# A change to a kernel

A Trainium2 kernel in raw Bass. Each change is traced through the code before it is run; then its result is given, and at the end why.

## The inputs

From the reference program:

~~~python
kernel_name = 'mk_adj_preln_d2_adj_r2_103d2d'
_drawn_inputs = setup_inputs
def setup_inputs(seed: int=0):
    np.random.seed(seed)
    _w = jnp.asarray
    def _rec_inputs():
        import jax
        import jax.numpy as jnp
        _gk = jax.random.key(seed)
        x = -0.000929 + 1 * jax.random.normal(jax.random.fold_in(_gk, 1), (4096, 128), jnp.float32)
        _w = (1.0 + jnp.arange(4096, dtype=jnp.float32)) ** (-0.5)
        _w = _w / _w.mean()
        _pij = jnp.clip(0.000976562 * _w[:, None] * _w[None, :], 0.0, 1.0)
        _a = jax.random.uniform(jax.random.fold_in(_gk, 2), (4096, 4096)) < _pij
        _a = jnp.logical_or(_a, jnp.eye(4096, dtype=bool))
        _af = _a.astype(jnp.float32)
        adj = _af
        return (x, adj)
    x, adj = _rec_inputs()
    def _L0_gnn_setup():
        import jax, jax.numpy as jnp
        import numpy as np
        N = 4096
        D = 128
        EDGE_P = 0.005
        key = jax.random.key(seed)
        kx, ka, kb = jax.random.split(key, 3)
        x = jax.random.normal(kx, (N, D), dtype=jnp.float32)
        adj = (jax.random.uniform(ka, (N, N)) < EDGE_P).astype(jnp.float32)
        adj = jnp.maximum(adj, jnp.eye(N, dtype=jnp.float32))
        beta = jax.random.uniform(kb, (1,), dtype=jnp.float32)
        return {'x': x, 'adj': adj, 'beta': beta}
    _L0_gnn_all = _L0_gnn_setup()
    _L0_gnn_in = {k: v for k, v in _L0_gnn_all.items() if k in ('beta',)}
    del _L0_gnn_all
    def _L1_gnn_setup():
        import jax, jax.numpy as jnp
        import numpy as np
        key = jax.random.key(seed)
        k1, k2, k3, k4 = jax.random.split(key, 4)
        n, in_dim, out_dim = (8192, 128, 128)
        h = jax.random.normal(k1, (n, in_dim), dtype=jnp.float32)
        adj = jax.random.uniform(k2, (n, n), dtype=jnp.float32)
        W_self = jax.random.normal(k3, (in_dim, out_dim), dtype=jnp.float32) * (1.0 / np.sqrt(in_dim))
        W_neigh = jax.random.normal(k4, (in_dim, out_dim), dtype=jnp.float32) * (1.0 / np.sqrt(in_dim))
        return {'h': h, 'adj': adj, 'W_self': W_self, 'W_neigh': W_neigh}
    _L1_gnn_all = _L1_gnn_setup()
    _L1_gnn_in = {k: v for k, v in _L1_gnn_all.items() if k in ('W_self', 'W_neigh')}
    del _L1_gnn_all
    return {'x': x, 'adj': adj, 'L0_gnn_beta': _L0_gnn_in['beta'], 'L1_gnn_W_self': _L1_gnn_in['W_self'], 'L1_gnn_W_neigh': _L1_gnn_in['W_neigh']}
def setup_inputs(seed=0):
    import zlib
    import numpy as np
    out = dict(_drawn_inputs(seed))
    spreads = {}
    factors = {}
    for name, (base, spread) in spreads.items():
        noise = np.random.default_rng([zlib.crc32(name.encode()), seed]).standard_normal(out[name].shape)
        drawn = base * np.exp(spread * noise) if base else spread * noise
        out[name] = jnp.asarray(drawn.astype(out[name].dtype))
    for name, factor in factors.items():
        out[name] = (out[name] * factor).astype(out[name].dtype)
    return out
~~~

## The kernel

This version passes the check below. Parts that the changes do not touch are left out, as marked.

~~~python
import concourse.bass as bass
from concourse import mybir
from contextlib import ExitStack
def gnn_program(nc, x_in, adj_in, beta_in, w_self_in, w_neigh_in, out):
    fp32, fp16, fp8 = mybir.dt.float32, mybir.dt.float16, mybir.dt.float8e4
    u8, i32 = mybir.dt.uint8, mybir.dt.int32
    ALU, ACT = mybir.AluOpType, mybir.ActivationFunctionType
    N, D = x_in.shape
    P = 128
    T = N // P
    ROWS = 512
    TPS = ROWS // P
    NS = N // ROWS
    PAIR, _, _ = pair_order(N)
    NP = len(PAIR)
    FAR = [k for k in range(NP) if PAIR[k][2]]
# ... lines 17 to 31 stand in the diff
    EPS = 1e-5
    EPS_COS = 1e-7
    PLAIN = 2.01
# ... lines 35 to 37 left out
    TW = 2 * D + 1
    XP = 4
    TX = T // XP
# ... lines 41 to 45 left out
    with ctx:
        def sb(name, shape, dt):
            return ctx.enter_context(nc.sbuf_tensor(name, shape, dt))
        def sem(name):
            return ctx.enter_context(nc.semaphore(name))
        adj_tb = sb("adj_t", [P, NS * T * ROWS], u8)
        x_sb = sb("x_sb", [P, T * AW], fp32)
        table = sb("table", [P, T * TW], fp16)
        unit_t = sb("unit_t", [P, 2 * N], fp16)
        stage = sb("stage", [P, 4 * TILE], fp32)
        word = sb("word", [P, 2 * TILE], fp32)
# ... lines 57 to 66 stand in the diff
        word16, near16, far16 = [b[:, :].bitcast(fp16) for b in (word, near, far)]
        room = [0] * NS
        def early(g, count):
            at = g * T * ROWS + 8 * ROWS + room[g]
            room[g] += 4 * count
            assert room[g] <= (T - 8) * ROWS
            return adj_t[:, at:at + 4 * count].bitcast(fp32)
# ... lines 74 to 84 left out
            return half[:, (a - lo) * D:(b - lo) * D]
        def by_tile(ap):
            return ap.rearrange("p (t d) -> p t d", d=D)
# ... lines 88 to 105 stand in the diff
        beta = small[:, 0:1]
        beta_s = small[:, 1:2]
        exp_scale = small[:, 2:3]
# ... lines 109 to 113 left out
        den_s = small[:, 16:20]
        rden = small[:, 20:24]
# ... lines 116 to 124 left out
        x_v3 = x_sb[:, :].rearrange("p (t a) -> p t a", a=AW)
        def x_row(t):
            return x_sb[:, t * AW:t * AW + D]
        def unit_hi(t, tiles):
            at = t // TPS * 2 * ROWS + t % TPS * P
            return unit_t[:, at:at + tiles * P]
        def unit_lo(t, tiles):
            at = t // TPS * 2 * ROWS + ROWS + t % TPS * P
            return unit_t[:, at:at + tiles * P]
        def h2_rows(a, b):
            return unit_t[:, :].bitcast(fp32)[:, a * D:b * D]
        def near_adj(k):
            s, p, _ = PAIR[k]
            at = (s * T + 2 * p) * ROWS
            return slice(at, at + TILE)
        def far_adj(k, flat):
            s, p, _ = PAIR[k]
            g = p * 2 // TPS
# ... lines 143 to 154 stand in the diff
            return table[:, t * TW + lo:t * TW + hi]
        tab_v = table[:, :].rearrange("p (t w) -> p t w", w=TW)
        def acc_bank(s, b):
            return (2 if s == NS - 1 else 0) + b
        def acc(s, t, lo=0, hi=D + 1):
            return ps[:, acc_bank(s, t // 2), (t % 2) * AW + lo:(t % 2) * AW + hi]
        FAR_ACC, TURN = 2, 3
        def far_acc(c, lo=0, hi=D + 1):
            return ps[:, FAR_ACC, c * AW + lo:c * AW + hi]
        def denominators(s):
            b = acc_bank(s, 0)
            return ps[:, b:b + 2, 0:2 * AW].rearrange("p b (h a) -> p b h a", h=2)[:, :, :, D]
        def two_rows(bank):
# ... lines 168 to 175 left out
        def half(buffer16, k, c, t, part, tiles=1):
# ... lines 177 to 179 left out
        HIGH, LOW = 1, 0
# ... lines 181 to 184 left out
        s_w = sem("weights_loaded")
# ... lines 186 to 209 left out
        s_adjd = sem("near_adj_ready")
        s_adjt_p = sem("far_adj_by_gpsimd")
        s_adjt_a = sem("far_adj_by_scalar")
        s_scores = sem("score_chunk_ready")
        s_exp = sem("exp_chunk_ready")
        s_elo = sem("word_chunk_ready")
# ... lines 216 to 220 left out
        s_spill = sem("far_rows_added")
        s_evac = sem("acc_bank_evacuated")
        s_var2 = sem("variance2_ready")
# ... lines 224 to 232 stand in the diff
        s_inv = sem("inverse_norms_loaded")
        s_inv_eps = sem("scaled_inverse_norms_ready")
# ... lines 235 to 245 stand in the diff
        def _(sp):
# ... lines 247 to 255 stand in the diff
                s = PAIR[k][0]
                if k >= 2:
                    sp.wait_ge(s_adjd, k - 1)
                sp.dma_start(stage[:, k % 2 * TILE:(k % 2 + 1) * TILE], adj_in[tile]).then_inc(s_near_in[k % 2], 16)
                tile += 1
                if PAIR[k][2]:
                    m = FAR_BEFORE[k]
                    if m >= 2:
                        sp.wait_ge(far_sem(m), m // 2)
                    sp.dma_start(stage[:, (2 + m % 2) * TILE:(3 + m % 2) * TILE], adj_in[tile]).then_inc(s_far_in[m % 2], 16)
                    tile += 1
# ... lines 267 to 282 stand in the diff
        def _(pool):
            pool.memset(c_scale, HS).then_inc(s_first, 1)
            pool.memset(c_minus, -1.0).then_inc(s_first, 1)
            pool.memset(neg_half, -0.5).then_inc(s_first, 1)
            pool.memset(ident, 0.0).then_inc(s_ident, 1)
            pool.memset(ones_w, 1.0).then_inc(s_ident, 1)
            pool.memset(no_edge[:, D:D + 1], N * TINY).then_inc(s_first, 1)
            pool.memset(tab_v[:, :, 2 * D:TW], 1.0).then_inc(s_first, 1)
            pool.wait_ge(s_ident, 2)
            pool.affine_select(out=ident, in_=ident, compare_op=ALU.not_equal, fill=1.0, base=0,
                               pattern=[[-1, P]], channel_multiplier=1).then_inc(s_ident, 1)
# ... lines 294 to 299 left out
            def inverse_std(i):
                part = slice(i * TX, (i + 1) * TX)
                pool.wait_ge(s_var, i + 1)
                pool.tensor_tensor(rstd[:, part], var_e[:, part], neg_half, ALU.pow).then_inc(s_rstd, 1)
            def inverse_norm(i):
                part = slice(i * TX, (i + 1) * TX)
                pool.wait_ge(s_norm2, i + 1)
                pool.tensor_tensor(rnorm[:, part], norm2_g[:, part], neg_half, ALU.pow).then_inc(s_rnorm, 1)
# ... lines 308 to 311 left out
            def convert(k):
                slot = k % 2
                pool.wait_ge(s_near_in[slot], (k // 2 + 1) * 16)
                pool.tensor_scalar(adj_tb[:, near_adj(k)], stage[:, slot * TILE:(slot + 1) * TILE], FP8_ONE, 0.0,
                                   ALU.mult, ALU.add).then_inc(s_adjd, 1)
            def mask_near(k):
                pool.wait_ge(s_elo, 2 * (k + 1))
                pool.wait_ge(s_adjd, k + 1)
                if k >= 2:
                    pool.wait_ge(s_pvd, k - 1)
                pool.tensor_tensor(ring(near, k), ring(word, k), adj_t[:, near_adj(k)], ALU.mult).then_inc(s_near, 1)
# ... lines 323 to 327 left out
            def convert_far(k):
                m = FAR_BEFORE[k]
                pool.wait_ge(s_far_in[0], (m // 2 + 1) * 16)
                if m == FAR_BEFORE[FIRST[2]]:
                    pool.wait_ge(s_tab, NS)
                    pool.wait_ge(s_mean, 1)
                pool.tensor_scalar(far_adj(k, adj_tb), stage[:, 2 * TILE:3 * TILE].rearrange("p (t c) -> p t c", t=TPS),
                                   FP8_ONE, 0.0, ALU.mult, ALU.add).then_inc(s_adjt_p, 1)
# ... lines 336 to 349 left out
            pool.tensor_scalar(small_norm[0:1, :], least_all[0:1, :], -PLAIN * HS * HS, None, ALU.is_gt
                               ).then_inc(s_flag, 1)
            inverse_norm(3)
            units(7)
# ... lines 354 to 364 stand in the diff
                pool.wait_ge(s_var2, TPS * (s + 1))
                if s >= 2:
                    pool.wait_ge(s_h2, (s - 1) * TPS)
                pool.tensor_scalar(var, mv2(s)[:, :, 1], 1.0, EPS, ALU.mult, ALU.add).then_inc(s_pool2, 1)
# ... lines 369 to 371 left out
                pool.tensor_tensor(var, var, c_scale, ALU.mult).then_inc(s_pool2, 1)
                pool.wait_ge(s_pool2, at + 3)
                pool.tensor_tensor(mean, mv2(s)[:, :, 0], var, ALU.mult).then_inc(s_pool2, 1)
                pool.wait_ge(s_pool2, at + 4)
                pool.tensor_tensor(mean, mean, c_minus, ALU.mult).then_inc(s_rs2, 1)
            for k in range(NP):
# ... lines 378 to 380 left out
                    low_parts(k // 2)
                if k + LEAD < NP:
                    convert(k + LEAD)
# ... lines 384 to 403 stand in the diff
            def unit_high(g):
                act.wait_ge(s_tp, g + 1)
                act.activation(unit_hi(g * TPS, TPS), ps[:, transpose_bank(g), :], ACT.Copy).then_inc(s_uhi, 1)
            for i in range(XP):
                act.wait_ge(s_scales, i + 1)
                for t in range(i * TX, (i + 1) * TX):
                    act.activation(h_rows(t, t + 1), x_row(t), ACT.Relu, bias=bias_h[:, t:t + 1], scale=scale_h[:, t:t + 1]
# ... lines 411 to 416 left out
            for t in range(3 * TPS, 4 * TPS):
                act.activation(u_rows(t, t + 1), h_rows(t, t + 1), ACT.Copy, scale=rnorm_s[:, t:t + 1]).then_inc(s_unit_a, 1)
            def table_high(g):
                a, b = g * TPS, (g + 1) * TPS
                act.activation(tab_v[:, a:b, D:2 * D], by_tile(h_rows(a, b)), ACT.Copy).then_inc(s_hh, 1)
            act.wait_ge(s_flag, 1)
            any_small = act.value_load(small_norm[0:1, :], min_val=0, max_val=1)
            def convert(k):
                m = FAR_BEFORE[k]
                act.wait_ge(s_far_in[1], (m // 2 + 1) * 16)
                if m == FAR_BEFORE[FIRST[2]] + 1:
                    act.wait_ge(s_tab, NS)
                    act.wait_ge(s_mean, 1)
                act.activation(far_adj(k, adj_tb), stage[:, 3 * TILE:4 * TILE].rearrange("p (t c) -> p t c", t=TPS),
                               ACT.Copy, scale=float(FP8_ONE)).then_inc(s_adjt_a, 1)
# ... lines 432 to 436 left out
            def exps(k, general):
# ... lines 438 to 443 left out
                for c in range(2):
# ... lines 445 to 447 left out
                    act.activation(half(word16, k, c, 0, HIGH, TPS), score(k, c), ACT.Exp, bias=exp_bias, scale=exp_scale)
                    act.activation(score(k, c), score(k, c), ACT.Exp, bias=exp_bias, scale=exp_scale).then_inc(s_exp, 1)
            def second_h(s, a=0, b=TPS):
                act.wait_ge(s_rs2, s + 1)
                for i in range(a, b):
# ... lines 453 to 462 stand in the diff
                    if k == 1:
                        unit_high(2)
                    if k % 2 == 0 and 3 <= k // 2 + 1 < NS:
                        unit_high(k // 2 + 1)
                    if k == 0 or k % 2 == 1 and (k + 1) // 2 < NS:
# ... lines 468 to 479 stand in the diff
                act.wait_ge(s_rnorm, XP)
                act.dma_start(inv_row.rearrange("(t p) -> p t", p=P), rnorm, allow_slow_non_contiguous=True
# ... lines 482 to 503 stand in the diff
            def then(ins):
                steps[0] += 1
                ins.then_inc(s_step, 1)
                dve.wait_ge(s_step, steps[0])
            mv_v = mv.rearrange("p (t c) -> p t c", c=2)
            no_edge_two = no_edge[:, 0:D + 1].unsqueeze(1).broadcast_to([P, 2, D + 1])
            def variances(i):
                dve.wait_ge(s_x[i], 16)
                for t in range(i * TX, (i + 1) * TX):
                    last = dve.bn_stats(stats[:, t * 6:(t + 1) * 6], x_row(t))
                then(last)
                for t in range(i * TX, (i + 1) * TX):
                    last = dve.bn_aggr(mv[:, t * 2:(t + 1) * 2], stats[:, t * 6:(t + 1) * 6])
                then(last)
                dve.tensor_scalar(var_e[:, i * TX:(i + 1) * TX], mv_v[:, i * TX:(i + 1) * TX, 1], EPS, None,
                                  ALU.add).then_inc(s_var, 1)
            def scales(i):
                part = slice(i * TX, (i + 1) * TX)
                dve.wait_ge(s_rstd, i + 1)
                then(dve.tensor_scalar(scale_h[:, part], rstd[:, part], HS, None, ALU.mult))
                dve.scalar_tensor_tensor(bias_h[:, part], mv_v[:, part, 0], -1.0, scale_h[:, part],
                                         ALU.mult, ALU.mult).then_inc(s_scales, 1)
            def norms(i):
                part = slice(i * TX, (i + 1) * TX)
                for t in range(i * TX, (i + 1) * TX):
                    dve.wait_ge(s_h, t + 1)
                    last = dve.tensor_tensor_reduce(
                        out=u_rows(t, t + 1), in0=h_rows(t, t + 1), in1=h_rows(t, t + 1),
                        scale=1.0, scalar=0.0, op0=ALU.mult, op1=ALU.add, accum_out=norm2[:, t:t + 1])
                then(last)
                dve.tensor_scalar(norm2_g[:, part], norm2[:, part], 1e-20, None, ALU.max).then_inc(s_norm2, 1)
            def units(g):
                dve.wait_ge(s_rnorm, g * TPS // TX + 1)
                for t in range(g * TPS, (g + 1) * TPS):
                    dve.tensor_scalar(u_rows(t, t + 1), h_rows(t, t + 1), rnorm[:, t:t + 1], HS,
                                      ALU.mult, ALU.mult).then_inc(s_unit, 1)
# ... lines 540 to 580 left out
            def new_rows(s):
# ... lines 582 to 584 left out
                for b in range(2):
                    rows = x_v3[:, s * TPS + 2 * b:s * TPS + 2 * b + 2, 0:D + 1]
                    total = two_rows(acc_bank(s, b))
                    last = dve.tensor_tensor(total, total, no_edge_two if s == 0 else rows, ALU.add)
# ... lines 589 to 592 left out
                for t in range(TPS):
                    ins = dve.scalar_tensor_tensor(x_row(s * TPS + t), acc(s, t, 0, D), rden[:, t:t + 1],
                                                   x_again[:, t * D:(t + 1) * D], ALU.mult, ALU.add)
                    if t % 2 == 1:
                        ins.then_inc(s_evac, 1)
            def row_stats(s):
                dve.wait_ge(s_evac, 2 * (s + 1))
                for t in range(TPS):
                    done = step_of(dve.bn_stats(stats2[:, 6 * t:6 * (t + 1)], x_row(s * TPS + t)))
                return done
            def row_moments(s, done):
                dve.wait_ge(s_step, done)
# ... lines 605 to 608 left out
            def scale_scores(k, c):
# ... lines 610 to 613 left out
                dve.tensor_scalar(f, f, inv_eps[:, 2 * p + c:2 * p + c + 1], 1.0, ALU.mult, ALU.add).then_inc(s_factor, 1)
# ... lines 615 to 619 left out
                dve.tensor_tensor(score(k, c), score(k, c), f, ALU.mult).then_inc(s_scaled, 1)
            def low_part(k, c):
                dve.wait_ge(s_exp, 2 * k + c + 1)
                dve.tensor_tensor(half(word16, k, c, 0, LOW, TPS), score(k, c), half(word16, k, c, 0, HIGH, TPS), ALU.subtract
                                  ).then_inc(s_elo, 1)
            def mask_far(k):
# ... lines 626 to 630 left out
                dve.tensor_tensor(
                    ring(far, m).rearrange("p (c t n) -> p c t n", c=2, t=TPS),
                    ps[:, TURN:TURN + 2, :].rearrange("p c (t n) -> p c t n", t=TPS),
                    far_adj(k, adj_t).rearrange("p t (c n) -> p c t n", c=2), ALU.mult).then_inc(s_far, 1)
            def spill(k):
                s, p, _ = PAIR[k]
                rows = x_v3[:, 2 * p:2 * p + 2, 0:D + 1]
                dve.wait_ge(s_pvt, FAR_BEFORE[k] + 1)
                if s == 0:
                    dve.tensor_tensor(rows, two_rows(FAR_ACC), no_edge_two, ALU.add).then_inc(s_spill, 1)
                else:
# ... lines 642 to 647 stand in the diff
                        scale_scores(k, 0)
                        scale_scores(k, 1)
                    low_part(k, 0)
                    low_part(k, 1)
                unit_low(2)
                for k in range(NP):
                    s, at = PAIR[k][0], k - FIRST[PAIR[k][0]]
                    if s >= 1 and at == 0:
                        new_rows(s - 1)
                    if s >= 1 and at == 1:
                        done = row_stats(s - 1)
                        if s == NS - 1:
                            row_moments(s - 1, done)
                    if s >= 1 and at == 2:
                        row_moments(s - 1, done)
                    if k + 2 < NP:
# ... lines 664 to 669 left out
                    if k + 1 < NP and PAIR[k + 1][2]:
                        mask_far(k + 1)
                    if k + 2 < NP:
# ... lines 673 to 678 stand in the diff
            began = steps[0]
            with dve.If(any_small < 1):
                attention(False)
            steps[0] = began
            with dve.If(any_small > 0):
                dve.wait_ge(s_rnorm, XP)
# ... lines 685 to 737 stand in the diff
            def ring_free(*item):
                at = AT[item]
                if at >= 3:
# ... lines 741 to 746 stand in the diff
                if g in (0, 7):
                    pe.wait_ge(s_unit_p, TPS if g == 0 else 2 * TPS)
                elif g == 3:
# ... lines 750 to 752 left out
                ring_free("unit", g)
                for t in range(TPS):
                    last = pe.transpose(ps[:, transpose_bank(g), t * P:(t + 1) * P], u_rows(g * TPS + t, g * TPS + t + 1), ident)
                last.then_inc(s_tp, 1)
            def score_product(k, c, i):
# ... lines 758 to 762 left out
                j = unit_lo(2 * p + c, 1) if i == 0 else unit_hi(2 * p + c, 1)
                rows = unit_lo(s * TPS, TPS) if i == 1 else unit_hi(s * TPS, TPS)
                ins = pe.matmul(score(k, c), j, rows, start=i == 0, stop=i == 2)
                if i == 2:
                    ins.then_inc(s_scores, 1)
            def turn(k, c, t):
                m = FAR_BEFORE[k]
                if c == 0 and t == 0 and m >= 1:
                    pe.wait_ge(s_far, m)
                if t == 0:
                    pe.wait_ge(s_elo, 2 * k + c + 1)
# ... lines 774 to 779 stand in the diff
                        score_product(k, c, i)
            def turns(k):
                for c in range(2):
                    for t in range(TPS):
                        turn(k, c, t)
            def attend_far(k):
# ... lines 786 to 790 left out
                for c in range(2):
                    for t in range(TPS):
                        rows = s * TPS + t
                        high, low = half(far16, m, c, t, HIGH), half(far16, m, c, t, LOW)
                        pe.matmul(far_acc(c), high, tab(rows, D, TW), start=c == 0 and t == 0, stop=False,
                                  skip_group_check=True)
                        pe.matmul(far_acc(c, 0, D), high, tab(rows, 0, D), start=False, stop=False, skip_group_check=True)
                        last = pe.matmul(far_acc(c), low, tab(rows, D, TW), start=False, stop=t == TPS - 1,
                                         skip_group_check=True)
                last.then_inc(s_pvt, 1)
            def attend_near(k):
# ... lines 802 to 805 left out
                if first and s == NS - 1:
                    pe.wait_ge(s_spill, NT)
                    pe.wait_ge(s_far, NT)
                elif first and s >= 1:
                    pe.wait_ge(s_evac, 2 * s)
                pe.wait_ge(s_near, k + 1)
                for c in range(2):
                    for t in range(TPS):
                        rows = 2 * p + c
                        high, low = half(near16, k, c, t, HIGH), half(near16, k, c, t, LOW)
                        pe.matmul(acc(s, t), high, tab(rows, D, TW), start=first and c == 0 and t % 2 == 0, stop=False,
                                  skip_group_check=True)
                        pe.matmul(acc(s, t, 0, D), high, tab(rows, 0, D), start=False, stop=False, skip_group_check=True)
                        last = pe.matmul(acc(s, t), low, tab(rows, D, TW), start=False, stop=end and c == 1,
                                         skip_group_check=True)
                last.then_inc(s_pvd, 1)
            def sum_of_h(a, b):
                for t in range(a, b):
                    pe.wait_ge(s_h, t + 1)
                    last = pe.matmul(ps[:, 1, 0:D], ones_w, h_rows(t, t + 1), start=t == 0, stop=t == T - 1)
                if b == T:
                    last.then_inc(s_hsum, 1)
# ... lines 828 to 836 left out
            pe.wait_ge(s_mean, 1)
            for k in range(NP):
                if k + 2 < NP:
# ... lines 840 to 845 stand in the diff
                    attend_near(k)
                if k + 1 < NP and PAIR[k + 1][2]:
# ... lines 848 to 964 stand in the diff
    for s in range(steps):
        own, later = [2 * s, 2 * s + 1], [*range(2 * s + 2, pairs)]
        at = 0 if s == 0 else min(2, len(later) - 1) if later else 0
        mine = own + later if s == 0 or not later else later[:at] + own[:1] + later[at:at + 1] + own[1:] + later[at + 1:]
        order += [(s, p, p // 2 > s) for p in mine]
    return order, steps, pairs
def packed(adj):
# ... lines 972 to 977 left out
    tiles = []
    for s, p, both in order:
# ... lines 980 to 1000 left out
~~~

## The check

Each version is built for the chip and then run in the instruction-level simulator with its race detector on. The run must end, and the outputs must be finite and agree with the reference within bounds. A version can fail by a data race, a semaphore race, a deadlock, NaN or inf, wrong values, a read of memory that it has not written, or a refusal by the build. The simulator fills memory that was never written with NaN and refuses most reads of bytes that still belong to an earlier tile.

## Change 1, to the kernel above

~~~diff
--- before.py
+++ after.py
@@ -17,15 +17,24 @@
     NT = len(FAR)
     FAR_BEFORE = [sum(m < k for m in FAR) for k in range(NP + 1)]
     FIRST = [min(k for k in range(NP) if PAIR[k][0] == s) for s in range(NS)] + [NP]
+    EARLY = NS - 3
     RING = [("unit", 0), ("unit", 1), ("score", 0, 0), ("score", 0, 1), ("score", 1, 0), ("score", 1, 1), ("unit", 2)]
     for k in range(2, NP):
         RING += [("score", k, 0), ("score", k, 1)]
         if k % 2 == 0 and 3 <= k // 2 + 1 < NS:
             RING += [("unit", k // 2 + 1)]
+        for g in range(EARLY):
+            at = k - 2 - (FIRST[g + 1] + 8)
+            if at == 0:
+                RING += [("h2", g)]
+            if at in (1, 2):
+                RING += [("product", g, at - 1)]
+    RING += [("product", EARLY - 1, 1)]
     AT = {item: i for i, item in enumerate(RING)}
     TILE = 2 * ROWS
     AW = 130
     WS = 32.0
+    TS = 16.0
     HS = 256.0
     E_BITS = 14
     LN2 = 0.6931471805599453
@@ -57,10 +66,10 @@
         near = sb("near", [P, 2 * TILE], fp32)
         far = sb("far", [P, 2 * TILE], fp32)
         x_again = sb("x_again", [P, ROWS], fp32)
+        w_parts = sb("w_parts", [P, 4 * D], fp16)
         ident = sb("ident", [P, P], fp32)[:, :]
         inv_eps = sb("inv_eps", [P, T], fp32)[:, :]
         small = sb("small", [P, 92], fp32)
-        spare = sb("spare", [P, 512], fp32)
         no_edge = sb("no_edge", [P, AW], fp32)
         ps = ctx.enter_context(nc.psum_tensor("ps", [P, 8, 512], fp32))
         adj_t = adj_tb[:, :].bitcast(fp8)
@@ -88,18 +97,8 @@
         neg_half = small[:, 32:40]
         c_scale = small[:, 40:44]
         c_minus = small[:, 44:48]
-        room2 = [0]
-        def late(count, dt):
-            size = count * (2 if dt == fp16 else 4) // 4
-            ap = stage[:, room2[0]:room2[0] + size]
-            room2[0] += size
-            return ap if dt == fp32 else ap.bitcast(dt)
-        w_in = late(2 * D, fp32)
-        w_hi, w_lo = late(2 * D, fp16), late(2 * D, fp16)
-        ident2 = late(P, fp16)
-        neigh = late(ROWS, fp32)
-        neigh_p = late(2 * ROWS, fp16)
-        parts_t = late(4 * ROWS, fp16)
+        w_in = x_again[:, 0:2 * D]
+        w_hi, w_lo = w_parts[:, 0:2 * D], w_parts[:, 2 * D:4 * D]
         least = small[:, 9:10]
         least_all = small[:, 10:11]
         small_norm = small[:, 11:12].bitcast(i32)
@@ -143,12 +142,18 @@
             at = (g * T + s * TPS) * ROWS
             block = flat[:, at:at + TPS * ROWS].rearrange("p (t c) -> p t c", c=ROWS)
             return block[:, :, (p * 2 % TPS) * P:(p * 2 % TPS + 2) * P]
-        def agg_bank(g):
-            return 4 * ((g + 1) % 2)
-        def post_bank(g):
-            return agg_bank(g) if g < NS - 1 else agg_bank(g + 1)
-        def out_bank(g, t):
-            return post_bank(g) + (3 if g == NS - 1 and t == TPS - 1 else 2)
+        def agg_bank(g, t):
+            return t // 2 * 4 + g % 2 * 2 + t % 2
+        def counts(g, t):
+            return ps[:, agg_bank(g, t):agg_bank(g, t) + 2, 2 * D]
+        def late_bank(i):
+            return 6 + i % 2
+        def h2_bank(s):
+            return 5 + AT["h2", s] % 3 if s < EARLY else late_bank(3 * (s - EARLY))
+        def product_bank(s, i):
+            return 5 + AT["product", s, i] % 3 if s < EARLY else late_bank(3 * (s - EARLY) + 1 + i)
+        def products_of(s, i, which):
+            return ps[:, product_bank(s, i), :].rearrange("p (t w d) -> p t w d", t=2, w=2)[:, :, which, :]
         def transpose_bank(g):
             return 5 + AT["unit", g] % 3
         def tab(t, lo=0, hi=TW):
@@ -224,9 +229,13 @@
         s_pool2 = sem("pool_step2")
         s_rs2 = sem("scales2_ready")
         s_h2 = sem("h2_ready")
+        s_h2_t = sem("h2_transposed")
+        s_h2_hi = sem("h2_high_ready")
+        s_h2_lo = sem("h2_low_ready")
+        s_prod = sem("h2_multiplied")
         s_hh2 = sem("table2_high_ready")
+        s_own = sem("own_product_added")
         s_tab2 = sem("table2_ready")
-        s_ident2 = sem("ident2_ready")
         s_least = sem("least_norm_ready")
         s_flag = sem("small_norm_known")
         s_inv_stored = sem("inverse_norms_stored")
@@ -235,11 +244,7 @@
         s_factor = sem("factor_step")
         s_scaled = sem("score_chunk_scaled")
         s_agg = sem("agg_ready")
-        s_neigh = sem("neigh_ready")
         s_wsplit = sem("weights_split")
-        s_post_t = sem("post_transposed")
-        s_post_c = sem("post_copied")
-        s_post_m = sem("post_multiplied")
         s_res = sem("result_ready")
         block = ctx.enter_context(nc.Block())
         @block.sync
@@ -247,9 +252,13 @@
             sp.dma_start(beta, beta_in.partition_broadcast(P)).then_inc(s_beta, 16)
             for i in range(XP):
                 sp.dma_start(x_v3[:, TX * i:TX * (i + 1), 0:D], x_v[:, TX * i:TX * (i + 1), :]).then_inc(s_x[i], 16)
+            sp.dma_start(w_in[:, 0:D], w_neigh_in).then_inc(s_w, 16)
+            sp.dma_start(w_in[:, D:2 * D], w_self_in).then_inc(s_w, 16)
             def load_x_again(s):
                 if s >= 1:
                     sp.wait_ge(s_evac, 2 * s)
+                else:
+                    sp.wait_ge(s_wsplit, 1)
                 sp.dma_start(by_tile(x_again[:, :]), x_v[:, s * TPS:(s + 1) * TPS, :]).then_inc(s_xr, 16)
             tile = 0
             for k in range(NP):
@@ -267,16 +276,11 @@
                 for again in range(NS):
                     if k == min(FIRST[again] + 8, NP - 1):
                         load_x_again(again)
-            sp.wait_ge(s_adjd, NP)
-            sp.wait_ge(s_adjt_p, NT // 2)
-            sp.wait_ge(s_adjt_a, NT // 2)
-            sp.dma_start(w_in[:, 0:D], w_neigh_in).then_inc(s_w, 16)
-            sp.dma_start(w_in[:, D:2 * D], w_self_in).then_inc(s_w, 16)
             for g in range(NS - 1):
                 sp.wait_ge(s_res, g + 1)
                 sp.dma_start(out_v[:, g * TPS:(g + 1) * TPS, :], x_v3[:, g * TPS:(g + 1) * TPS, 0:D]).then_inc(s_out, 16)
             for a, b in ((T - TPS, T - 1), (T - 1, T)):
-                sp.wait_ge(s_res, NS + 1 + b - (T - 1))
+                sp.wait_ge(s_res, NS - 1 + b - (T - TPS))
                 sp.dma_start(out_v[:, a:b, :], x_v3[:, a:b, 0:D]).then_inc(s_out, 16)
             sp.wait_ge(s_out, 16 * (NS + 1))
         @block.gpsimd
@@ -354,11 +358,6 @@
             convert(1)
             convert(2)
             convert_far(2)
-            def second_low(g):
-                a, b = g * TPS, (g + 1) * TPS
-                pool.wait_ge(s_hh2, g + 1)
-                pool.tensor_tensor(tab_v[:, a:b, 0:D], by_tile(h2_rows(a, b)), tab_v[:, a:b, D:2 * D], ALU.subtract
-                                   ).then_inc(s_tab2, 1)
             def scales_of_x2(s):
                 var, mean = var2(s), mean2(s)
                 at = s * 4
@@ -384,20 +383,10 @@
                     if PAIR[k + LEAD][2] and FAR_BEFORE[k + LEAD] % 2 == 0:
                         convert_far(k + LEAD)
                 for done in range(NS - 2):
-                    if k == FIRST[done + 1] + 4:
+                    if k == FIRST[done + 1] + 3:
                         scales_of_x2(done)
-                    if k == FIRST[done + 1] + 8:
-                        second_low(done)
-            second_low(5)
             scales_of_x2(6)
             scales_of_x2(7)
-            second_low(6)
-            second_low(7)
-            pool.wait_ge(s_adjt_a, NT // 2)
-            pool.memset(ident2, 0.0).then_inc(s_ident2, 1)
-            pool.wait_ge(s_ident2, 1)
-            pool.affine_select(out=ident2, in_=ident2, compare_op=ALU.not_equal, fill=1.0, base=0,
-                               pattern=[[-1, P]], channel_multiplier=1).then_inc(s_ident2, 1)
         @block.scalar
         def _(act):
             act.preload_act_table(ACT.Exp)
@@ -453,10 +442,13 @@
                     t = s * TPS + i
                     act.activation(h2_rows(t, t + 1), x_row(t), ACT.Relu, bias=mean2(s)[:, i:i + 1], scale=var2(s)[:, i:i + 1]
                                    ).then_inc(s_h2, 1)
-            def second_high(s):
-                a, b = s * TPS, (s + 1) * TPS
-                act.wait_ge(s_h2, b)
-                act.activation(tab_v[:, a:b, D:2 * D], by_tile(h2_rows(a, b)), ACT.Copy).then_inc(s_hh2, 1)
+            def h2_high(s):
+                act.wait_ge(s_h2_t, s + 1)
+                act.activation(unit_hi(s * TPS, TPS), ps[:, h2_bank(s), :], ACT.Copy).then_inc(s_h2_hi, 1)
+            def second_high(s, i):
+                a = s * TPS + 2 * i
+                act.wait_ge(s_prod, 2 * s + i + 1)
+                act.activation(tab_v[:, a:a + 2, D:2 * D], products_of(s, i, 0), ACT.Copy, scale=TS / (HS * WS)).then_inc(s_hh2, 1)
             def all_exps(general):
                 for k in range(NP):
                     exps(k, general)
@@ -468,12 +460,18 @@
                         table_high((k + 1) // 2)
                     if k + 2 < NP and PAIR[k + 2][2] and FAR_BEFORE[k + 2] % 2 == 1:
                         convert(k + 2)
-                    for s in range(NS - 3):
-                        if k == FIRST[s + 1] + 6:
+                    for s in range(EARLY):
+                        at = k - (FIRST[s + 1] + 6)
+                        if at == 0:
                             second_h(s, 0, 2)
-                        if k == FIRST[s + 1] + 7:
+                        if at == 1:
                             second_h(s, 2, TPS)
-                            second_high(s)
+                        if at == 4:
+                            h2_high(s)
+                        if at == 5:
+                            second_high(s, 0)
+                        if at == 6:
+                            second_high(s, 1)
             with act.If(any_small < 1):
                 all_exps(False)
             with act.If(any_small > 0):
@@ -482,22 +480,19 @@
                               ).then_inc(s_inv_stored, 16)
                 act.wait_ge(s_inv_stored, 16)
                 all_exps(True)
-            for s in range(5, NS):
-                second_h(s)
-                second_high(s)
-            for g in range(NS):
-                b0 = post_bank(g)
-                if g >= 1:
-                    act.wait_ge(s_post_m, g)
-                for i in range(2 if g < NS - 1 else 1):
-                    act.wait_ge(s_post_t, 2 * g + i + 1)
-                    act.activation(parts_t[:, i * 2 * ROWS:(i + 1) * 2 * ROWS], ps[:, b0 + i, :].bitcast(fp16), ACT.Copy
-                                   ).then_inc(s_post_c, 1)
-            for i, own in enumerate((slice(0, 2 * P), slice(2 * P, 3 * P), slice(3 * P, 4 * P))):
-                act.wait_ge(s_post_t, 2 * NS + i)
-                act.activation(parts_t[:, 2 * ROWS:4 * ROWS].rearrange("p (a c) -> p a c", a=2)[:, :, own],
-                               ps[:, post_bank(NS - 1) + 1, :].bitcast(fp16).rearrange("p (a c) -> p a c", a=2)[:, :, own],
-                               ACT.Copy).then_inc(s_post_c, 1)
+            second_high(EARLY - 1, 1)
+            second_h(5)
+            h2_high(5)
+            second_h(6)
+            second_high(5, 0)
+            second_high(5, 1)
+            h2_high(6)
+            second_high(6, 0)
+            second_high(6, 1)
+            second_h(7)
+            h2_high(7)
+            second_high(7, 0)
+            second_high(7, 1)
         @block.vector
         def _(dve):
             steps = [0]
@@ -642,6 +637,21 @@
                     if k == FIRST[s]:
                         dve.wait_ge(s_spill, FAR_BEFORE[k])
                     dve.tensor_tensor(rows, two_rows(FAR_ACC), rows, ALU.add).then_inc(s_spill, 1)
+            def split_weights():
+                dve.wait_ge(s_w, 32)
+                then(dve.tensor_scalar(w_hi, w_in, WS, None, ALU.mult))
+                dve.scalar_tensor_tensor(w_lo, w_in, WS, w_hi, ALU.mult, ALU.subtract).then_inc(s_wsplit, 1)
+            def h2_low(s):
+                dve.wait_ge(s_h2_hi, s + 1)
+                dve.tensor_tensor(unit_lo(s * TPS, TPS), ps[:, h2_bank(s), :], unit_hi(s * TPS, TPS), ALU.subtract
+                                  ).then_inc(s_h2_lo, 1)
+            def second_rows(s, i):
+                a = s * TPS + 2 * i
+                rows = x_v3[:, a:a + 2, 0:D]
+                dve.wait_ge(s_hh2, 2 * s + i + 1)
+                dve.scalar_tensor_tensor(rows, products_of(s, i, 1), 1.0 / (HS * WS), rows, ALU.mult, ALU.add).then_inc(s_own, 1)
+                dve.scalar_tensor_tensor(tab_v[:, a:a + 2, 0:D], products_of(s, i, 0), TS / (HS * WS),
+                                         tab_v[:, a:a + 2, D:2 * D], ALU.mult, ALU.subtract).then_inc(s_tab2, 1)
             def attention(general):
                 for k in range(2):
                     if general:
@@ -673,6 +683,14 @@
                         low_part(k + 2, 1)
                     if k % 2 == 0 and 3 <= k // 2 + 2 < NS:
                         unit_low(k // 2 + 2)
+                    if k == 4:
+                        split_weights()
+                    for g in range(EARLY):
+                        after = k - (FIRST[g + 1] + 8)
+                        if after == 0:
+                            h2_low(g)
+                        if after in (1, 2):
+                            second_rows(g, after - 1)
                 new_rows(NS - 1)
                 done = row_stats(NS - 1)
                 row_moments(NS - 1, done)
@@ -685,53 +703,34 @@
                 dve.tensor_scalar(inv_eps[:, 0:T], rnorm, EPS_COS * HS * HS, None, ALU.mult).then_inc(s_inv_eps, 1)
                 dve.wait_ge(s_inv_eps, 1)
                 attention(True)
-            dve.wait_ge(s_w, 32)
-            then(dve.tensor_scalar(w_hi, w_in, WS, None, ALU.mult))
-            dve.scalar_tensor_tensor(w_lo, w_in, WS, w_hi, ALU.mult, ALU.subtract).then_inc(s_wsplit, 1)
-            def result(g, cols, products):
-                dve.wait_ge(s_post_m, products)
-                bank = out_bank(g, cols.start // D)
-                rows = x_v3[:, g * TPS + cols.start // D:g * TPS + cols.stop // D, 0:D]
-                dve.scalar_tensor_tensor(rows, ps[:, bank, cols].rearrange("p (t d) -> p t d", d=D), 1.0 / (HS * WS), rows,
-                                         ALU.mult, ALU.add).then_inc(s_res, 1)
+            for s in range(EARLY, NS):
+                h2_low(s)
+                second_rows(s, 0)
+                second_rows(s, 1)
+            def add_aggregate(g, t, part):
+                dve.wait_ge(s_own, 2 * (g + 1))
+                row = x_row(g * TPS + t)
+                cols = slice(part * D, (part + 1) * D)
+                return dve.scalar_tensor_tensor(row, ps[:, agg_bank(g, t), cols], rden[:, t:t + 1], row, ALU.mult, ALU.add)
             for g in range(NS - 1):
-                b0 = agg_bank(g)
                 dve.wait_ge(s_agg, g + 1)
-                then(dve.tensor_scalar(den_s, ps[:, b0:b0 + 4, 2 * D], 1.0, None, ALU.max))
+                for t in (0, 2):
+                    last = dve.tensor_scalar(den_s[:, t:t + 2], counts(g, t), 1.0, TS, ALU.max, ALU.mult)
+                then(last)
                 then(dve.reciprocal(rden, den_s))
                 for t in range(TPS):
-                    last = dve.tensor_scalar(neigh[:, t * D:(t + 1) * D], ps[:, b0 + t, 0:D], rden[:, t:t + 1], None,
-                                             ALU.mult)
+                    last = add_aggregate(g, t, 0)
                 then(last)
                 for t in range(TPS):
-                    last = dve.scalar_tensor_tensor(neigh[:, t * D:(t + 1) * D], ps[:, b0 + t, D:2 * D],
-                                                    rden[:, t:t + 1], neigh[:, t * D:(t + 1) * D], ALU.mult, ALU.add)
-                then(last)
-                then(dve.tensor_copy(neigh_p[:, 0:ROWS], neigh))
-                dve.tensor_tensor(neigh_p[:, ROWS:2 * ROWS], neigh, neigh_p[:, 0:ROWS], ALU.subtract
-                                  ).then_inc(s_neigh, 1)
-                if g < NS - 2:
-                    result(g, slice(0, ROWS), g + 1)
+                    last = add_aggregate(g, t, 1)
+                last.then_inc(s_res, 1)
             g = NS - 1
             for t in range(TPS):
-                own, low = slice(t * D, (t + 1) * D), slice(ROWS + t * D, ROWS + (t + 1) * D)
-                bank = agg_bank(g) + t
                 dve.wait_ge(s_agg, g + t + 1)
-                then(dve.tensor_scalar(den_s[:, t:t + 1], ps[:, bank, 2 * D:TW], 1.0, None, ALU.max))
+                then(dve.tensor_scalar(den_s[:, t:t + 1], ps[:, agg_bank(g, t), 2 * D:TW], 1.0, TS, ALU.max, ALU.mult))
                 then(dve.reciprocal(rden[:, t:t + 1], den_s[:, t:t + 1]))
-                then(dve.tensor_scalar(neigh[:, own], ps[:, bank, 0:D], rden[:, t:t + 1], None, ALU.mult))
-                then(dve.scalar_tensor_tensor(neigh[:, own], ps[:, bank, D:2 * D], rden[:, t:t + 1], neigh[:, own],
-                                              ALU.mult, ALU.add))
-                if t == 0:
-                    dve.wait_ge(s_post_t, 2 * g)
-                then(dve.tensor_copy(neigh_p[:, own], neigh[:, own]))
-                dve.tensor_tensor(neigh_p[:, low], neigh[:, own], neigh_p[:, own], ALU.subtract).then_inc(s_neigh, 1)
-                if t == 1:
-                    result(g - 1, slice(0, ROWS), g)
-                if t == 2:
-                    result(g, slice(0, 2 * D), g + 1)
-            result(g, slice(2 * D, 3 * D), g + 2)
-            result(g, slice(3 * D, 4 * D), g + 3)
+                then(add_aggregate(g, t, 0))
+                add_aggregate(g, t, 1).then_inc(s_res, 1)
         @block.tensor
         def _(pe):
             pe.wait_ge(s_ident, 3)
@@ -741,6 +740,10 @@
                     last = RING[at - 3]
                     if last[0] == "unit":
                         pe.wait_ge(s_ulo, last[1] + 1)
+                    elif last[0] == "h2":
+                        pe.wait_ge(s_h2_lo, last[1] + 1)
+                    elif last[0] == "product":
+                        pe.wait_ge(s_tab2, 2 * last[1] + last[2] + 1)
                     else:
                         pe.wait_ge(s_elo, 2 * last[1] + last[2] + 1)
             def unit_transpose(g):
@@ -774,6 +777,40 @@
                 ins = pe.transpose(turned(k, c)[:, t * P:(t + 1) * P], ring(word, k, c, 1)[:, t * P:(t + 1) * P], ident)
                 if c == 1 and t == TPS - 1:
                     ins.then_inc(s_turn, 1)
+            def late_free(i):
+                pe.wait_ge(s_elo, 2 * NP)
+                pe.wait_ge(s_h2_lo, EARLY)
+                pe.wait_ge(s_tab2, 2 * EARLY)
+                if i >= 2:
+                    before = i - 2
+                    if before % 3 == 0:
+                        pe.wait_ge(s_h2_lo, EARLY + before // 3 + 1)
+                    else:
+                        pe.wait_ge(s_tab2, 2 * EARLY + before // 3 * 2 + before % 3)
+            def h2_transposes(s):
+                pe.wait_ge(s_h2, TPS * (s + 1))
+                if s < EARLY:
+                    ring_free("h2", s)
+                else:
+                    late_free(3 * (s - EARLY))
+                for t in range(TPS):
+                    last = pe.transpose(ps[:, h2_bank(s), t * P:(t + 1) * P], h2_rows(s * TPS + t, s * TPS + t + 1), ident)
+                last.then_inc(s_h2_t, 1)
+            def h2_products(s, i):
+                if s < EARLY:
+                    ring_free("product", s, i)
+                else:
+                    late_free(3 * (s - EARLY) + 1 + i)
+                if s == 0 and i == 0:
+                    pe.wait_ge(s_wsplit, 1)
+                pe.wait_ge(s_h2_lo, s + 1)
+                for t in range(2):
+                    tile = s * TPS + 2 * i + t
+                    to = ps[:, product_bank(s, i), t * 2 * D:(t + 1) * 2 * D]
+                    pe.matmul(to, unit_lo(tile, 1), w_hi, start=t == 0, stop=False, skip_group_check=True)
+                    pe.matmul(to, unit_hi(tile, 1), w_lo, start=False, stop=False, skip_group_check=True)
+                    last = pe.matmul(to, unit_hi(tile, 1), w_hi, start=False, stop=True, skip_group_check=True)
+                last.then_inc(s_prod, 1)
             def scores(k):
                 for c in range(2):
                     for i in range(3):
@@ -840,6 +877,12 @@
                     scores(k + 2)
                     if k % 2 == 0 and 3 <= k // 2 + 2 < NS:
                         unit_transpose(k // 2 + 2)
+                for g in range(EARLY):
+                    after = k - (FIRST[g + 1] + 8)
+                    if after == 0:
+                        h2_transposes(g)
+                    if after in (1, 2):
+                        h2_products(g, after - 1)
                 if PAIR[k][2]:
                     attend_far(k)
                 else:
@@ -848,117 +891,52 @@
                     turns(k + 1)
                 if PAIR[k][2]:
                     attend_near(k)
-            def transpose_parts(g, which, tiles):
-                dst = ps[:, post_bank(g) + which, :].bitcast(fp16)
-                for part in range(2):
-                    for t in tiles:
-                        if which == 1:
-                            src = neigh_p[:, part * ROWS + t * D:part * ROWS + (t + 1) * D]
-                        else:
-                            src = tab(g * TPS + t, D - part * D, 2 * D - part * D)
-                        at = part * ROWS + t * P
-                        last = pe.transpose(dst[:, at:at + P], src, ident2)
-                last.then_inc(s_post_t, 1)
-            def multiply_parts(g, which, tiles):
-                w = slice(D - which * D, 2 * D - which * D)
-                for t in tiles:
-                    at = which * 2 * ROWS + t * P
-                    high, low = parts_t[:, at:at + P], parts_t[:, at + ROWS:at + ROWS + P]
-                    for i, (a, b) in enumerate(((low, w_hi), (high, w_lo), (high, w_hi))):
-                        new_bank = t == 0 or out_bank(g, t) != out_bank(g, t - 1)
-                        last = pe.matmul(ps[:, out_bank(g, t), t * P:(t + 1) * P], a, b[:, w],
-                                         start=(which == 0 and new_bank and i == 0), stop=(which == 1 and i == 2),
-                                         skip_group_check=True)
-                if which == 1:
-                    last.then_inc(s_post_m, 1)
             ALL = range(TPS)
             pe.wait_ge(s_adjd, NP)
             pe.wait_ge(s_adjt_p, NT // 2)
             pe.wait_ge(s_adjt_a, NT // 2)
             def aggregate(g, t, b):
                 at = (g * T + b) * ROWS + t * P
-                return pe.matmul(ps[:, agg_bank(g) + t, 0:TW], adj_t[:, at:at + P], tab(b), start=(b == 0),
+                return pe.matmul(ps[:, agg_bank(g, t), 0:TW], adj_t[:, at:at + P], tab(b), start=(b == 0),
                                  stop=(b == T - 1))
-            def table_rows(b):
-                if b % TPS == 0:
-                    pe.wait_ge(s_tab2, b // TPS + 1)
-            def post_transposes(g):
-                pe.wait_ge(s_neigh, g + 1)
-                transpose_parts(g, 0, ALL)
-                transpose_parts(g, 1, ALL)
-            def post_products(g):
-                pe.wait_ge(s_post_c, 2 * (g + 1))
-                multiply_parts(g, 0, ALL)
-                multiply_parts(g, 1, ALL)
-            for b in range(T - TPS):
-                table_rows(b)
-                for t in ALL:
-                    aggregate(0, t, b)
+            def first_group(a, b):
+                for chunk in range(a, b):
+                    if chunk % 2 == 0:
+                        pe.wait_ge(s_tab2, chunk // 2 + 1)
+                    for t in ALL:
+                        last = aggregate(0, t, chunk)
+                return last
+            pe.wait_ge(s_elo, 2 * NP)
+            pe.wait_ge(s_evac, 2 * (NS - 1))
+            pe.wait_ge(s_tab2, 2 * EARLY)
+            first_group(0, 8)
+            h2_transposes(5)
+            first_group(8, 12)
+            h2_products(5, 0)
+            h2_products(5, 1)
+            h2_transposes(6)
+            first_group(12, 16)
+            h2_products(6, 0)
+            h2_products(6, 1)
+            h2_transposes(7)
+            first_group(16, 24)
+            h2_products(7, 0)
+            h2_products(7, 1)
+            first_group(24, T).then_inc(s_agg, 1)
             pe.wait_ge(s_evac, 2 * NS)
-            for b in range(2 * TPS):
-                for t in ALL:
-                    aggregate(1, t, b)
-            for b in range(T - TPS, T):
-                table_rows(b)
-                for t in ALL:
-                    last = aggregate(0, t, b)
-            last.then_inc(s_agg, 1)
-            for b in range(2 * TPS, T):
-                for t in ALL:
-                    last = aggregate(1, t, b)
-                if b == T * 5 // 8:
-                    pe.wait_ge(s_ident2, 2)
-                    pe.wait_ge(s_wsplit, 1)
-                    post_transposes(0)
-                if b == T * 7 // 8:
-                    post_products(0)
-            last.then_inc(s_agg, 1)
-            for g in range(2, NS - 1):
-                pe.wait_ge(s_res, g - 1)
+            for g in range(1, NS - 1):
+                if g >= 2:
+                    pe.wait_ge(s_res, g - 1)
                 for b in range(T):
                     for t in ALL:
                         last = aggregate(g, t, b)
-                    if b == T // 4:
-                        post_transposes(g - 1)
-                    if b == T // 2:
-                        post_products(g - 1)
                 last.then_inc(s_agg, 1)
             g = NS - 1
             pe.wait_ge(s_res, g - 1)
             for t in ALL:
                 for b in range(T):
                     last = aggregate(g, t, b)
-                    if t == 1 and b == T // 4:
-                        pe.wait_ge(s_neigh, g)
-                        transpose_parts(g - 1, 0, ALL)
-                        transpose_parts(g - 1, 1, ALL)
-                    if t == 2 and b == T // 8:
-                        pe.wait_ge(s_post_c, 2 * g)
-                        multiply_parts(g - 1, 0, ALL)
-                        multiply_parts(g - 1, 1, ALL)
-                        transpose_parts(g, 0, ALL)
-                    if t == 2 and b == T * 3 // 4:
-                        pe.wait_ge(s_neigh, g + 2)
-                        transpose_parts(g, 1, [0, 1])
-                    if t == 2 and b == T - 1:
-                        pe.wait_ge(s_res, g)
-                        pe.wait_ge(s_post_c, 2 * g + 1)
-                        multiply_parts(g, 0, ALL)
-                    if t == 3 and b == T // 4:
-                        pe.wait_ge(s_post_c, 2 * g + 2)
-                        multiply_parts(g, 1, [0, 1])
-                    if t == 3 and b == T * 5 // 8:
-                        pe.wait_ge(s_neigh, g + 3)
-                        transpose_parts(g, 1, [2])
-                    if t == 3 and b == T - 2:
-                        pe.wait_ge(s_post_c, 2 * g + 3)
-                        pe.wait_ge(s_res, g + 1)
-                        multiply_parts(g, 1, [2])
                 last.then_inc(s_agg, 1)
-            pe.wait_ge(s_neigh, g + 4)
-            transpose_parts(g, 1, [3])
-            pe.wait_ge(s_post_c, 2 * g + 4)
-            multiply_parts(g, 1, [3])
 def pair_order(n):
     steps, pairs = n // 512, n // 256
     order = []
~~~

### Trace

1. Hunks in order.
- Constants: `EARLY` = 5, and `RING` gains h2 and product items. `TS` = 16.
- SBUF: `w_parts` is added, `spare` removed, `w_in` moves to `x_again[:, 0:256]`, and the `late` buffers go.
- Banks: new `agg_bank(g, t)`, `counts`, `late_bank`, `h2_bank`, `product_bank`.
- Semaphores: `s_h2_t`, `s_h2_hi`, `s_h2_lo`, `s_prod`, `s_own` are added. The post, neigh and ident2 ones are removed.
- SP: weights load early, `s_wsplit` gates `load_x_again(0)`, and the result counts change.
- Pool: scales move to +3; `second_low` and ident2 go.
- ACT: `h2_high` and `second_high(s, i)`.
- DVE: `split_weights`, `h2_low`, `second_rows`, a new tail.
- PE: `late_free`, `h2_transposes`, `h2_products`, new aggregation.

2. Schedule numbers. NS = 8 and step sizes are 16, 14, ..., 2, so FIRST = 0, 16, 30, 42, 52, 60, 66, 70, 72. `FIRST[g+1] + 8` is 24, 38, 50, 60, 68. Does PE issue in `RING` order? PE trip k issues scores(k+2), then a unit, then the h2 or product item. The ring entry for k+2 tests `k - 2 - (FIRST[g + 1] + 8)`, the same number. For g=4, h2 is at PE 68, product 0 at 69 and product 1 at 70. The ring loop ends at 71, covering PE 69, and the appended `("product", EARLY - 1, 1)` supplies the last. Orders agree.

3. Ring waits for g=0: score 26,0; 26,1; h2 0; 27,0; 27,1; product 0,0; 28,0; 28,1; product 0,1; 29,0; 29,1; 30,0. Product 0,0 waits `s_h2_lo` 1; product 0,1 waits `s_tab2` 1; score 30,0 waits `s_tab2` 2. Each names the last reader of its bank, since DVE reads after ACT through `s_h2_hi` or `s_hh2`. DVE is strict FIFO, so its `s_own` read precedes the `s_tab2` one. No collision follows.

4. Can these waits cycle? DVE 24 ends in `h2_low(0)`, which needs ACT 26. ACT 26 needs scores(26) and the h2 transposes, both PE 24. Those need `s_h2` 4 from ACT 22 and 23, hence Pool 19, hence `row_moments(0)` at DVE 18. `mask_far(25)` in DVE 24 needs turns(25), later in PE 24, which does not wait for `h2_low`. PE 25 issues scores(27), then waits `s_h2_lo` 1 for the product. ACT 27 needs both. DVE 25 needs ACT 27, DVE 26 needs ACT 28 and PE 26. Every edge points back. Waits inside exps and masks are left out; their visible ring reuse is two trips back.

5. Last early group: h2 by ACT 66 and 67 after Pool 63; `h2_high(4)` at ACT 70, `second_high(4, 0)` at 71, `(4, 1)` after the loop. DVE 70 waits `s_hh2` 10; PE product(4,1) at 70 needs only the elo of score 71,0, given by DVE 69. ACT can finish exps(71) without DVE 70, since its scores come from PE 69. No cycle.

6. Is Pool at +3 too early? `scales_of_x2(s)` waits `s_var2` 4(s+1), produced at +2. Its WAR wait on `s_h2` is kept: s=5 at k=69 needs 16, from ACT 59. After the loop s=6 needs 20 (ACT 67) and s=7 needs 24 (`second_h(5)`).

7. Overlay in `unit_t`. h2 rows of group g occupy fp16 columns 1024g to 1024g+1023, exactly the hi and lo halves of group g. Does `h2_high` destroy rows still being transposed? It waits `s_h2_t`, incremented by the last transpose; matmuls complete in order per the Trainium skill's tensor engine page. `h2_low` waits `s_h2_hi`, and products wait `s_h2_lo`. Scores of later steps use groups at or above their step. Closed.

8. Weights. SP loads both, `s_w` reaches 32, and DVE splits at k=4. `load_x_again(0)` at SP k=8 would overwrite `w_in`, but has `sp.wait_ge(s_wsplit, 1)`. Tiles through k=8 are already issued, so DVE 4 is not starved. `w_lo` reads `w_hi` after `then`. Both branches of the If add one step and `steps[0] = began` resets. The old first load carried no wait, which argues that `x_again` had no earlier user, though some scratch lines are left out. `w_parts` takes 1024 B while `spare` frees 2048 B.

9. Products. `unit_hi(tile, 1)` is [d, node], `w_hi` [d, 256]; output is 256 columns per tile, two tiles per bank. Start is only at t=0. That clears the bits of the whole bank, and t=1 overwrites first, then accumulates, as the Trainium skill's PSUM page says. Which 0 is neigh, matching `w_in[:, 0:D]`; which 1 is self.

10. Tables. Group s is last used in attention at step s, and PE issues its products afterwards; `s_prod` orders the ACT write and `s_hh2` the DVE write. The ones column is untouched. `second_rows` changes `x_v3` after ACT read it for h2. The value is TS·h·W, and the sum is divided by TS·max(count, 1), so the algebra matches aggregate-then-multiply. Values near 16 times a few fit fp16.

11. Late part. Items 0 to 8 alternate banks 6 and 7. `late_free(3)` waits `s_tab2` 11, (4) 12, (5) `s_h2_lo` 7, (6) 13, (7) 14, (8) `s_h2_lo` 8. Each matches the item two back. ACT order h2(5), high(5), h2(6), second_high(5), high(6), second_high(6), h2(7), high(7), second_high(7) matches PE's production. DVE reaches `h2_low(5)` after `new_rows(7)`, which of PE's work needs only the loop. PE waiting for `s_h2_lo` 6 is served.

12. Aggregation banks: even g has 0, 1, 4, 5; odd g has 2, 3, 6, 7. Group 0 starts after `s_evac` 14 (banks 0, 1), `s_elo` 144 and `s_tab2` 10 (bank 5); bank 4 was read by `mask_far`, covered by `pe.wait_ge(s_far, NT)`. Late items use 6 and 7, the last acc 2 and 3, disjoint. Group 1 follows `s_evac` 16 and `s_tab2` 16. Group 2 waits `s_res` 1, group 7 waits 6. Chunk c waits `s_tab2` c//2+1, the increment for tiles c and c+1; chunk 30 waits 16.

13. DVE tail. `counts(g, 0)` and `(g, 2)` cover adjacent bank pairs, shape [P, 2], with one PSUM input. Denominator, reciprocal and low part are separated by `then`; the high part follows another. First row read waits `s_own` 2(g+1). `s_agg` reaches 7, then 8 to 11 as waited. `s_res` reaches 7 then 11; SP waits 10 and 11. The high part of row t lies on the increment itself.

14. Every count, bank and overlay above closes. The riskiest access is `h2_high` writing over the fp32 h2 rows, closed by `act.wait_ge(s_h2_t, s + 1)`; next is the `x_again` reuse, closed by `s_wsplit`. Residual doubt lies in left-out waits and scratch definitions. The forecast is a pass.

Verdict before the run: it passes the check (chance of passing: 87 in 100).

### Result

The version passed the check. It also gave the right result on a Trainium2 chip.

## Why change 1 passed

A near version failed with a data race:

~~~text
PsumBankConflict: PSUM bank conflict (core 0): DVE READ(ps) and the earlier Activation READ(ps) both use PSUM bank 7, partitions 0-31, and nothing orders them: the earlier instruction is Activation instruction #183 and engine DVE is only synchronized with Activation instructions through #181.
Prior Instruction I-1314 : ACT Activation wait:S[h2_multiplied]>=1 out=[dt.float16@table_set+128:[[8224, 128], [257, 2], [1, 128]]] in=[dt.float32@ps_set+3584:[[4096, 128], [256, 2], [1, 128]], 0, 0.001953125, 0] func=ActivationFunctionType.Copy  update:S[table2_high_ready]++1
[cut]
~~~

From that version to this one:

~~~diff
--- before.py
+++ after.py
@@ -145,7 +145,6 @@
         def agg_bank(g, t):
             return t // 2 * 4 + g % 2 * 2 + t % 2
-        def counts(g):
-            halves = ps[:, :, :].rearrange("p (a b c) w -> p a b c w", a=2, b=2)
-            return halves[:, :, g % 2, :, 2 * D]
+        def counts(g, t):
+            return ps[:, agg_bank(g, t):agg_bank(g, t) + 2, 2 * D]
         def late_bank(i):
             return 6 + i % 2
@@ -650,7 +649,6 @@
                 a = s * TPS + 2 * i
                 rows = x_v3[:, a:a + 2, 0:D]
-                dve.wait_ge(s_prod, 2 * s + i + 1)
+                dve.wait_ge(s_hh2, 2 * s + i + 1)
                 dve.scalar_tensor_tensor(rows, products_of(s, i, 1), 1.0 / (HS * WS), rows, ALU.mult, ALU.add).then_inc(s_own, 1)
-                dve.wait_ge(s_hh2, 2 * s + i + 1)
                 dve.scalar_tensor_tensor(tab_v[:, a:a + 2, 0:D], products_of(s, i, 0), TS / (HS * WS),
                                          tab_v[:, a:a + 2, D:2 * D], ALU.mult, ALU.subtract).then_inc(s_tab2, 1)
@@ -717,5 +715,7 @@
             for g in range(NS - 1):
                 dve.wait_ge(s_agg, g + 1)
-                then(dve.tensor_scalar(den_s.rearrange("p (a c) -> p a c", a=2), counts(g), 1.0, TS, ALU.max, ALU.mult))
+                for t in (0, 2):
+                    last = dve.tensor_scalar(den_s[:, t:t + 2], counts(g, t), 1.0, TS, ALU.max, ALU.mult)
+                then(last)
                 then(dve.reciprocal(rden, den_s))
                 for t in range(TPS):
~~~

The easiest place to break is `products_of(s, i, ...)`: one PSUM bank holds both products, and two engines read it. ACT's `second_high` copies half 0, and DVE's `second_rows` reads half 1, then half 0. The halves are different columns of the same bank and partitions. The Trainium skill's PSUM page states the rule: ScalarE and VectorE must not access one bank × quadrant at the same time, even read against read and at disjoint columns.

Here `dve.wait_ge(s_hh2, 2 * s + i + 1)` stands before the first DVE read. `s_hh2` is raised by ACT's copy itself, so that copy has finished.

The near version put `dve.wait_ge(s_prod, 2 * s + i + 1)` there, and waited on `s_hh2` only before the second DVE operation. `s_prod` is met for ACT and DVE together. The message shows this: the ACT read waits for `h2_multiplied` >= 1, updates `table2_high_ready`, and starts at `ps_set+3584`, which is 7 × 512, bank 7. `("product", 0, 0)` has ring index 65, and 5 + 65 % 3 is 7. The DVE instruction is not named; it is likely the `products_of(s, i, 1)` read, the only one without the `s_hh2` wait before it.

The trace in hindsight. The forecast was right. Step 3 decided it: DVE reads after ACT "through `s_hh2`", the exact order that the near version lacked. One side remark is false: step 5 says product(4,1) "needs only the elo of score 71,0"; `h2_products` also waits for `s_h2_lo` 5, already met for product(4,0), so the no-cycle finding stands. The other recounted schedule, ring, bank and semaphore numbers hold. Steps 4 and 5 rested on left-out waits in the exponentials and masks, and step 8 inferred from the old unwaited load that `x_again` had no earlier user. The result settles these for the checker, and the chip run gave right values. Step 14 ranked the h2 overlay as riskiest, while the near version broke at the shared product bank.

To carry over. A wait on the matmul alone orders neither reader against the other, even for disjoint columns.
